# A change to a kernel

A Trainium2 kernel in raw Bass. Each change is traced through the code before it is run; then its result is given, and at the end why.

## The inputs

From the reference program:

~~~python
kernel_name = 'mk_rec_standalone_d1_rec_r8_1d18ba'
~~~

The reference program's inputs, by name, type and shape:

~~~text
r_X: int32 [2048, 39]
L0_rec_emb_table: float32 [39000, 64]
L0_rec_WQ: float32 [3, 64, 64]
L0_rec_WK: float32 [3, 64, 64]
L0_rec_WV: float32 [3, 64, 64]
L0_rec_WR: float32 [3, 64, 64]
L0_rec_W1: float32 [2496, 512]
L0_rec_b1: float32 [512]
L0_rec_W2: float32 [512, 256]
L0_rec_b2: float32 [256]
L0_rec_W3: float32 [256, 1]
L0_rec_b3: float32 [1]
L0_rec_Wlin: float32 [2496, 1]
~~~

## The kernel

This version passes the check below.

~~~python
import itertools
from contextlib import ExitStack
import concourse.bass as bass
from concourse import mybir
F32 = mybir.dt.float32
F32R = mybir.dt.float32r
I32 = mybir.dt.int32
ALU = mybir.AluOpType
ACTF = mybir.ActivationFunctionType
AX = mybir.AxisListType
def autoint(nc, X, table, WQ, WK, WV, WR, W1, b1, W2, b2, W3, b3, Wlin, out):
    BATCH, F = X.shape
    VOCAB = table.shape[0] // F
    D = table.shape[1]
    L = WQ.shape[0]
    H = 2
    DH = D // H
    N1, N2 = W1.shape[1], W2.shape[1]
    TB = 128
    TILES = BATCH // TB
    NP = TB // 2
    UP = 8
    C = UP * F
    UL = NP // UP
    NU = L * UL
    TOTAL = TILES * NU
    XC = NP * F
    FC = (F + 1) // 2
    LASTW = (F - 2 * (FC - 1)) * D
    BK = 4
    NB = FC // BK
    ER = 10
    HF = H * F
    FOLDS = (F - 1).bit_length()
    KR = 64 + F
    W = 512
    KC = N1 // 128
    EAT = W - TB
    G = UP
    SR = 256
    YR = HF + D
    VS = 3
    PS = 2
    XS = 5
    EXP_AT, PV_AT, NEW_AT = 1, 2, 3
    LEAD = 2
    STEPS = TOTAL + NEW_AT + 1
    L1_STEPS = FC - 1
    H1T_AT = L1_STEPS
    L2_AT = H1T_AT + 1
    NEXT = 19
    FIELDS_AT = [2, 1, 2, 1, 1, 2, 2, 2, 2, 1, 1, 1, 2, 2, 2, 2, 2, 1, 2, 2, 2, 1, 2, 1]
    FIRST_FIELDS_AT = [9] + FIELDS_AT[5:6] * 8 + FIELDS_AT[9:18]
    SHUFFLE_AT = {9: 0, 10: 1, 11: 2, 17: 3, 21: 4}
    LIN_AT = {20: 0, 22: 1, 23: 2, 0: 3, 1: 4, 2: 5, 3: 6, 4: 7}
    LIN_FROM = 20
    LAG = NU - NEXT
    GATHERED = list(itertools.accumulate(FIELDS_AT[NEXT:] + FIELDS_AT[:NEXT]))
    FIRST_GATHERED = list(itertools.accumulate(FIRST_FIELDS_AT))
    def chunk_steps(gathered, first, start):
        steps = []
        for n in range(FC):
            ready = first + next(i for i, done in enumerate(gathered) if done >= min(2 * n + 2, F)) + 1
            steps.append(max(ready, steps[-1] + 1 if steps else start))
        return steps
    CHUNK_STEPS = chunk_steps(GATHERED, -LAG, 2 - LAG)
    FIRST_CHUNK_STEPS = chunk_steps(FIRST_GATHERED, 0, 0)
    def chunk_at(s):
        if s in FIRST_CHUNK_STEPS:
            return 1, FIRST_CHUNK_STEPS.index(s)
        for t in (s // NU + 1, s // NU + 2):
            at = s - (t - 1) * NU
            if 1 < t < TILES and at in CHUNK_STEPS:
                return t, CHUNK_STEPS.index(at)
        return None
    def fields_at(s):
        if s < len(FIRST_GATHERED):
            return 1, range(FIRST_GATHERED[s] - FIRST_FIELDS_AT[s], FIRST_GATHERED[s])
        t, i = (s + LAG) // NU + 1, (s + LAG) % NU
        n = FIELDS_AT[s % NU]
        return (t, range(GATHERED[i] - n, GATHERED[i])) if 1 < t < TILES else (t, range(0))
    ctx = ExitStack()
    with ctx:
        def sb(name, shape, dt=F32):
            return ctx.enter_context(nc.sbuf_tensor(name, shape, dt))
        def bank(name):
            return ctx.enter_context(nc.psum_tensor(name, [128, W], F32))
        def sem(name):
            return ctx.enter_context(nc.semaphore(name))
        ident = sb("ident", [128, 128])
        ones_c = sb("ones_c", [128, 1])
        w_hi = sb("w_hi", [128, L, 3 * 128], F32R)
        w_lo = sb("w_lo", [128, L, 3 * 128], F32R)
        w1 = sb("w1", [128, FC, N1])
        w2 = sb("w2", [128, KC, N2])
        b1_b = sb("b1_b", [128, N1])
        b2_b = sb("b2_b", [128, N2])
        w3_b = sb("w3_b", [128, N2])
        b3_b = sb("b3_b", [128, 1])
        wl_in = sb("wl_in", [F, 2, D])
        wl = sb("wl", [128, F])
        idx_in = sb("idx_in", [128, TILES, F], I32)
        f_off = sb("f_off", [128, F], I32)
        idx_t = sb("idx_t", [128, 2, F], I32)
        emb = sb("emb", [128, ER, 2 * D])
        embT = sb("embT", [128, 2, FC, TB])
        xs = sb("xs", [128, L + 1, XC])
        x_hi = sb("x_hi", [128, XS, C], F32R)
        x_lo = sb("x_lo", [128, XS, C], F32R)
        w_all = embT[:, 1].rearrange("q c b -> q (c b)")[:, 0:L * (3 * 128 + D)].rearrange("q (l c) -> q l c", l=L)
        yv = sb("yv", [128, L, UP, YR])
        v_sb = sb("v_sb", [KR, VS, H, G, DH])
        v_x = sb("v_x", [KR, VS, G, DH])
        mx = sb("mx", [KR, G, H])
        sd = sb("sd", [KR, G, H, F])
        pe_sb = sb("pe_sb", [KR, G, H, F])
        den = sb("den", [KR, G, H])
        rd = sb("rd", [KR, G, H])
        pn = sb("pn", [KR, PS, G, H, 64])
        pt = sb("pt", [KR, G, 2, F])
        red = sb("red", [128, TILES * NP])
        w_in = red[0:D, 0:2 * L * D].rearrange("q (k d) -> q k d", d=D)
        wT = red[0:D, 2 * L * D:4 * L * D].rearrange("q (k d) -> q k d", d=D)
        h1 = sb("h1", [128, N1])
        h1T = sb("h1T", [128, KC, 128])
        h2 = sb("h2", [128, N2])
        h2w = sb("h2w", [128, N2])
        dnn = sb("dnn", [128, TILES])
        att_o = sb("att_o", [128, TILES])
        dnn_o = sb("dnn_o", [128, TILES])
        tot = sb("tot", [128, TILES])
        y_out = sb("y_out", [TILES, 128])
        X0, X1, Ob, Mb = (bank(n) for n in ("X0", "X1", "Ob", "Mb"))
        XB = [X0, X1]
        SV = ctx.enter_context(nc.psum_tensor("SV", [128, 4 * W], F32))
        sv_regions = SV[0:KR, :].rearrange("q (g w) -> q g w", w=SR)
        sv_scores = sv_regions[:, :, 0:HF].rearrange("q g (h f) -> q g h f", f=F)
        sv_values = sv_regions[:, :, HF:HF + D].rearrange("q g (h c) -> q h g c", c=DH)
        ld_w = sem("ld_w")
        ld_i = sem("ld_i")
        ld_d = sem("ld_d")
        pre_pool = sem("pre_pool")
        pre_dve = sem("pre_dve")
        pre_pe = sem("pre_pe")
        weights_ready = sem("weights_ready")
        idx_ready = sem("idx_ready")
        idx_copied = sem("idx_copied")
        gathered = [sem(f"gathered{k}") for k in range(2 * ER)]
        first_tr_ps = sem("first_tr_ps")
        first_embT = sem("first_embT")
        tr_ps = sem("tr_ps")
        embT_ready = sem("embT_ready")
        shuffled = sem("shuffled")
        l1_ps = sem("l1_ps")
        h1_ready = sem("h1_ready")
        h1T_ps = sem("h1T_ps")
        h1T_ready = sem("h1T_ready")
        l2_ps = sem("l2_ps")
        h2_ready = sem("h2_ready")
        h2w_ready = sem("h2w_ready")
        lin_step = sem("lin_step")
        red_done = sem("red_done")
        red_last = sem("red_last")
        dchain = sem("dchain")
        xh_ready = sem("xh_ready")
        xl_ready = sem("xl_ready")
        y_ps = sem("y_ps")
        y_ready = sem("y_ready")
        sv_ps = sem("sv_ps")
        v_ready = sem("v_ready")
        v_moved = [sem(f"v_moved{k}") for k in range(VS)]
        mx_ready = sem("mx_ready")
        sd_ready = sem("sd_ready")
        e_ready = sem("e_ready")
        den_ready = sem("den_ready")
        rd_ready = sem("rd_ready")
        pn_ready = sem("pn_ready")
        t_ps = sem("t_ps")
        pt_ready = sem("pt_ready")
        o_ps = sem("o_ps")
        x_new = sem("x_new")
        fin_pe = sem("fin_pe")
        fin_dve = sem("fin_dve")
        fin_act = sem("fin_act")
        stored = sem("stored")
        LD_W = 16 * (2 + 2 * L + 2 * L + 2)
        LD_D = 16 * 7
        block = ctx.enter_context(nc.Block())
        def regions(j):
            return slice(j * (G // 2), (j + 1) * (G // 2))
        def landed(eng, t, f):
            at = f % (2 * ER)
            eng.wait_ge(gathered[at], 16 * (t * len(range(at, F, 2 * ER)) + f // (2 * ER) + 1))
        def chunk_count(t, n):
            return (t - 1) * FC + n + 1
        def layer_of(u):
            return (u % NU) // UL
        def tile_step(s):
            return s // NU, s % NU
        def layer_cols(u):
            return slice((u % UL) * C, (u % UL + 1) * C)
        def x_pair(u, e, p):
            at = (u % UL) * C + p * F
            return xs[64 * e:64 * e + D, layer_of(u), at:at + F]
        def at_least(eng, semaphore, value):
            if value > 0:
                eng.wait_ge(semaphore, value)
        @block.sync
        def _(sp):
            sp.dma_start(idx_in[:], X.rearrange("(t p) f -> p t f", p=TB)).then_inc(ld_i, 16)
            sp.dma_start(w_in[:, 0:L, :], WQ.rearrange("l d c -> d l c")).then_inc(ld_w, 16)
            sp.dma_start(w_in[:, L:2 * L, :], WK.rearrange("l d c -> d l c")).then_inc(ld_w, 16)
            sp.wait_ge(pre_pool, 1)
            for l in range(L):
                for e in range(2):
                    lo = 64 * e
                    sp.dma_start(w_all[lo:lo + D, l, 256 + lo:256 + lo + D], WR[l]).then_inc(ld_w, 16)
                    sp.dma_start(w_all[lo:lo + D, l, 384:384 + D], WV[l]).then_inc(ld_w, 16)
            for e in range(2):
                sp.dma_start(wl_in[:, e, :], Wlin.rearrange("(f d) o -> f (d o)", f=F)).then_inc(ld_w, 16)
            sp.dma_start(w1[:, 0:FC - 1, :],
                         W1[0:(FC - 1) * 128, :].rearrange("(c p) n -> p c n", p=128)).then_inc(ld_d, 16)
            sp.dma_start(w1[0:LASTW, FC - 1, :], W1[(FC - 1) * 128:, :]).then_inc(ld_d, 16)
            sp.dma_start(w2[:], W2.rearrange("(c p) n -> p c n", p=128)).then_inc(ld_d, 16)
            sp.dma_start(b1_b[:], b1[None, :].to_broadcast([128, N1])).then_inc(ld_d, 16)
            sp.dma_start(b2_b[:], b2[None, :].to_broadcast([128, N2])).then_inc(ld_d, 16)
            sp.dma_start(w3_b[:], W3.rearrange("n o -> o n").to_broadcast([128, N2])).then_inc(ld_d, 16)
            sp.dma_start(b3_b[:], b3[None, :].to_broadcast([128, 1])).then_inc(ld_d, 16)
            for u in range(TOTAL):
                sp.wait_ge(v_ready, u + 1)
                for b in range(2):
                    lo, hi = 64 * b, 64 * (1 - b)
                    sp.dma_start(v_x[hi:hi + F, u % VS, :, :], v_sb[lo:lo + F, u % VS, 1 - b, :, :]).then_inc(v_moved[u % VS], 16)
            sp.wait_ge(fin_act, 1)
            sp.dma_start(out.rearrange("(t p) o -> t (p o)", p=128), y_out[:]).then_inc(stored, 16)
            sp.wait_ge(stored, 16)
        def shuffle(eng, t, k, e, odd):
            n = BK - 1 if odd and k == NB - 1 else BK
            src = embT[64 * odd:64 * odd + D, t % 2, k * BK:k * BK + n, NP * e:NP * (e + 1)]
            dst = xs[64 * e:64 * e + D, 0, :].rearrange("q (p f) -> q f p", f=F)
            f0 = 2 * BK * k + odd
            return eng.tensor_copy(dst[:, f0:f0 + 2 * (n - 1) + 1:2, :], src)
        @block.gpsimd
        def _(pool):
            nc.gpsimd.memset(w_all, 0.0).then_inc(pre_pool, 1)
            nc.gpsimd.iota(f_off[:], pattern=[[VOCAB, F]], base=0, channel_multiplier=0).then_inc(pre_pool, 1)
            nc.gpsimd.memset(ident[:], 0.0).then_inc(pre_pool, 1)
            pool.wait_ge(pre_pool, 3)
            nc.gpsimd.affine_select(out=ident[:], in_=ident[:], compare_op=ALU.not_equal, fill=1.0, base=0,
                                    pattern=[[-1, 128]], channel_multiplier=1).then_inc(pre_pool, 1)
            nc.gpsimd.memset(pn[:], 0.0).then_inc(pre_pool, 1)
            def gather(t, f):
                n = f // 2
                if f == 0:
                    nc.gpsimd.tensor_copy(idx_t[:, t % 2, :], idx_in[:, t, :]).then_inc(idx_copied, 1)
                    pool.wait_ge(idx_copied, t + 1)
                before = t * FC + n - ER
                if f % 2 == 0 and 0 <= before < FC:
                    pool.wait_ge(first_tr_ps, before // BK + 1)
                elif f % 2 == 0 and before >= FC:
                    pool.wait_ge(tr_ps, before - FC + 1)
                nc.gpsimd.indirect_dma_start(
                    out=emb[:, n % ER, f % 2 * D:(f % 2 + 1) * D], out_offset=None, in_=table,
                    in_offset=bass.IndirectOffsetOnAxis(ap=idx_t[:, t % 2, f:f + 1], axis=0),
                ).then_inc(gathered[f % (2 * ER)], 16)
            def shuffle_for(t, k):
                pool.wait_ge(embT_ready, (t - 1) * FC + BK * (k + 1))
                pool.wait_ge(sv_ps, 2 * ((t - 1) * NU + UL))
                pool.wait_ge(xl_ready, (t - 1) * NU + UL)
                for e in range(2):
                    for odd in range(2):
                        pool.wait_ge(shuffled, t * NB * 4 + k * 4 + e * 2 + odd)
                        shuffle(nc.gpsimd, t, k, e, odd).then_inc(shuffled, 1)
                pool.wait_ge(shuffled, t * NB * 4 + k * 4 + 4)
            def lin(t, k):
                n_steps = (t * UL + k) * FOLDS
                pool.wait_ge(x_new, t * NU + (L - 1) * UL + k + 1)
                prod = xs[:, L, k * C:(k + 1) * C].rearrange("p (n f) -> p n f", f=F)
                nc.gpsimd.tensor_tensor(prod, prod, wl[:, None, :].to_broadcast([128, UP, F]),
                                        ALU.mult).then_inc(lin_step, 1)
                n, done = F, 1
                while n > 1:
                    half = (n + 1) // 2
                    pool.wait_ge(lin_step, n_steps + done)
                    at = t * NP + k * UP
                    dst = red[:, at:at + UP] if n == 2 else prod[:, :, 0:n - half]
                    a, b = prod[:, :, 0:n - half], prod[:, :, half:n]
                    if n == 2:
                        a, b = a.rearrange("p n o -> p (n o)"), b.rearrange("p n o -> p (n o)")
                    nc.gpsimd.tensor_tensor(dst, a, b, ALU.add).then_inc(red_done if n == 2 else lin_step, 1)
                    n, done = half, done + 1
                pool.wait_ge(red_done, t * UL + k + 1)
            pool.wait_ge(idx_ready, 1)
            for f in range(F):
                gather(0, f)
            pool.wait_ge(first_tr_ps, NB)
            for s in range(TOTAL):
                t, ts = tile_step(s)
                at_least(pool, o_ps, s - PV_AT)
                for f in fields_at(s)[1]:
                    gather(fields_at(s)[0], f)
                shuffles = ts in SHUFFLE_AT and t + 1 < TILES
                lin_tile = t if ts >= LIN_FROM else t - 1
                lins = ts in LIN_AT and lin_tile >= 0
                if shuffles or lins:
                    for back in range(min(4, s + 1)):
                        for f in fields_at(s - back)[1]:
                            landed(pool, fields_at(s - back)[0], f)
                if shuffles:
                    shuffle_for(t + 1, SHUFFLE_AT[ts])
                if lins:
                    lin(lin_tile, LIN_AT[ts])
            for k in range(LIN_AT[0], UL - 1):
                lin(TILES - 1, k)
        @block.tensor
        def _(pe):
            pe.wait_ge(pre_pool, 5)
            pe.wait_ge(ld_w, LD_W)
            for k in range(2 * L):
                nc.tensor.transpose(X0[0:D, k * D:(k + 1) * D], w_in[:, k, :], ident[0:D, 0:D])
            nc.tensor.transpose(X1[0:128, 0:F], wl_in[:].rearrange("f e d -> f (e d)"),
                                ident[0:F, 0:F]).then_inc(pre_pe, 1)
            pe.wait_ge(pre_dve, 1)
            for l in range(L):
                for h in range(H):
                    for e in range(2):
                        last = nc.tensor.matmul([Ob, Mb][h][64 * e:64 * e + D, l * D:(l + 1) * D],
                                                wT[DH * h:DH * (h + 1), L + l, :],
                                                wT[DH * h:DH * (h + 1), l, :], start=True, stop=True)
            last.then_inc(pre_pe, 1)
            pe.wait_ge(weights_ready, 1)
            pe.wait_ge(ld_d, LD_D)
            def first_embedding(k):
                at_least(pe, first_embT, k)
                for c in range(BK):
                    n = k * BK + c
                    w = LASTW if n == FC - 1 else 128
                    for f in range(2 * n, min(2 * n + 2, F)):
                        landed(pe, 0, f)
                    last = nc.tensor.transpose(Mb[0:w, c * 128:(c + 1) * 128], emb[:, n % ER, 0:w], ident[:])
                last.then_inc(first_tr_ps, 1)
            def embedding(t, n):
                w = LASTW if n == FC - 1 else 128
                for f in range(2 * n, min(2 * n + 2, F)):
                    landed(pe, t, f)
                at_least(pe, embT_ready, chunk_count(t, n) - 1)
                nc.tensor.transpose(Ob[0:w, EAT:EAT + TB], emb[:, n % ER, 0:w], ident[:]).then_inc(tr_ps, 1)
            def dense(t, s):
                if s < L1_STEPS:
                    if s == 0:
                        at_least(pe, h2_ready, t)
                    for n in ([0, 1] if s == 0 else [s + 1]):
                        w = LASTW if n == FC - 1 else 128
                        last = nc.tensor.matmul(Mb[:], embT[0:w, t % 2, n, :], w1[0:w, n, :],
                                                start=(n == 0), stop=(n == FC - 1))
                    if s == L1_STEPS - 1:
                        last.then_inc(l1_ps, 1)
                elif s == H1T_AT:
                    pe.wait_ge(h1_ready, t + 1)
                    for c in range(KC):
                        last = nc.tensor.transpose(Mb[:, c * 128:(c + 1) * 128], h1[:, c * 128:(c + 1) * 128], ident[:])
                    last.then_inc(h1T_ps, 1)
                elif s < L2_AT + 2:
                    pe.wait_ge(h1T_ready, t + 1)
                    for c in range((s - L2_AT) * (KC // 2), (s - L2_AT + 1) * (KC // 2)):
                        last = nc.tensor.matmul(Mb[:, 0:N2], h1T[:, c, :], w2[:, c, :], start=(c == 0), stop=(c == KC - 1))
                    if s == L2_AT + 1:
                        last.then_inc(l2_ps, 1)
            def product(out_ps, l, at, slot):
                nc.tensor.matmul(out_ps, w_hi[:, l, at:at + 128], x_lo[:, slot, :], start=True, stop=False)
                nc.tensor.matmul(out_ps, w_lo[:, l, at:at + 128], x_hi[:, slot, :], start=False, stop=False)
                return nc.tensor.matmul(out_ps, w_hi[:, l, at:at + 128], x_hi[:, slot, :], start=False, stop=True)
            def transposes(u, j):
                for g in range(G // 2):
                    last = nc.tensor.transpose(XB[j][0:KR, g * 128:g * 128 + KR],
                                               pn[:, u % PS, j * (G // 2) + g, :, :].rearrange("q h f -> q (h f)")[:, 0:KR],
                                               ident[0:KR, 0:KR])
                last.then_inc(t_ps, 1)
            def scores(u):
                l = layer_of(u)
                for j in range(2):
                    if j == 0:
                        at_least(pe, v_ready, u)
                    for pp in range(2):
                        for e, b in ((0, 0), (1, 1), (0, 1), (1, 0)):
                            p = 4 * j + 2 * pp + b
                            at = ((2 * j + e) * 2 + pp) * SR
                            last = nc.tensor.matmul(SV[64 * b:64 * b + F, at:at + YR], x_pair(u, e, p),
                                                    yv[64 * e:64 * e + D, l, p, :],
                                                    start=True, stop=True, skip_group_check=True)
                    last.then_inc(sv_ps, 1)
            def attended(u):
                pe.wait_ge(v_moved[u % VS], 32 * (u // VS + 1))
                for p in range(UP):
                    j, pp, b = p // 4, p % 4 // 2, p % 2
                    if p % 4 == 0:
                        pe.wait_ge(pt_ready, 2 * u + j + 1)
                    for e in range(2):
                        g = (2 * j + e) * 2 + pp
                        for h in range(H):
                            lo, po = 64 * h, 64 * e + DH * h
                            v = v_sb[lo:lo + F, u % VS, h, g, :] if b == h else v_x[lo:lo + F, u % VS, g, :]
                            last = nc.tensor.matmul(Ob[po:po + DH, p * F:(p + 1) * F], v, pt[lo:lo + F, g, b, :],
                                                    start=False, stop=True, skip_group_check=True)
                last.then_inc(o_ps, 1)
            for k in range(NB):
                first_embedding(k)
            pe.wait_ge(first_embT, NB)
            for s in range(STEPS):
                t, ts = tile_step(s)
                u = s - PV_AT
                if s < TOTAL:
                    pe.wait_ge(xl_ready, s + 1)
                    for h in range(H):
                        at_least(pe, pt_ready, 2 * (u - 1) + h + 1)
                        product(XB[h][:, 0:C], layer_of(s), h * 128, s % XS).then_inc(y_ps, 1)
                    dense(t, ts)
                at_least(pe, x_new, min(u, TOTAL))
                if chunk_at(s):
                    embedding(*chunk_at(s))
                if 0 <= u < TOTAL:
                    if chunk_at(s - 1):
                        pe.wait_ge(embT_ready, chunk_count(*chunk_at(s - 1)))
                    product(Ob[:, 0:C], layer_of(u), 256, u % XS)
                    pe.wait_ge(pn_ready, u + 1)
                    for j in range(2):
                        pe.wait_ge(y_ready, min(2 * s + j + 1, 2 * TOTAL))
                        transposes(u, j)
                if s < TOTAL:
                    pe.wait_ge(y_ready, 2 * s + 2)
                    scores(s)
                if 0 <= u < TOTAL:
                    attended(u)
            pe.wait_ge(red_done, TILES * UL - 1)
            pe.wait_ge(red_last, 1)
            for t in range(TILES):
                for e in range(2):
                    lo = 64 * e
                    last = nc.tensor.matmul(X0[lo:lo + NP, t:t + 1], red[lo:lo + D, t * NP:(t + 1) * NP],
                                            ones_c[lo:lo + D, :], start=True, stop=True)
            last.then_inc(fin_pe, 1)
            pe.wait_ge(fin_dve, 2)
            nc.tensor.transpose(X1[0:TILES, 0:128], tot[:], ident[:]).then_inc(fin_pe, 1)
        @block.scalar
        def _(act):
            def first_embedding(k):
                act.wait_ge(first_tr_ps, k + 1)
                n = BK - 1 if k == NB - 1 else BK
                last = nc.scalar.copy(embT[:, 0, k * BK:k * BK + n, :].rearrange("q c b -> q (c b)"), Mb[:, 0:n * 128])
                if n < BK:
                    last = nc.scalar.copy(embT[0:LASTW, 0, k * BK + n, :], Mb[0:LASTW, n * 128:])
                last.then_inc(first_embT, 1)
            def evacuate_embedding(t, n):
                w = LASTW if n == FC - 1 else 128
                act.wait_ge(tr_ps, chunk_count(t, n))
                nc.scalar.copy(embT[0:w, t % 2, n, :], Ob[0:w, EAT:EAT + TB]).then_inc(embT_ready, 1)
            def split_high(u):
                if u % NU < UL:
                    act.wait_ge(shuffled, (u // NU + 1) * NB * 4)
                else:
                    act.wait_ge(x_new, u - UL + 1)
                at_least(act, o_ps, u - XS + 1)
                nc.scalar.copy(x_hi[:, u % XS, :], xs[:, layer_of(u), layer_cols(u)]).then_inc(xh_ready, 1)
            act.wait_ge(weights_ready, 1)
            for k in range(NB):
                first_embedding(k)
            for u in range(LEAD):
                split_high(u)
            for s in range(STEPS):
                t, ts = tile_step(s)
                u = s - NEW_AT
                if 0 <= u < TOTAL:
                    act.wait_ge(o_ps, u + 1)
                    if layer_of(u) == L - 1:
                        at_least(act, red_done, (u // NU - 1) * UL + u % UL + 1)
                    nc.scalar.activation(xs[:, layer_of(u) + 1, layer_cols(u)], Ob[:, 0:C], ACTF.Relu).then_inc(x_new, 1)
                if chunk_at(s - 1):
                    evacuate_embedding(*chunk_at(s - 1))
                if s + LEAD < TOTAL:
                    split_high(s + LEAD)
                if s < TOTAL:
                    at_least(act, sv_ps, 2 * s)
                    for h in range(H):
                        act.wait_ge(y_ps, 2 * s + h + 1)
                        nc.scalar.copy(yv[:, layer_of(s), :, h * F:(h + 1) * F],
                                       XB[h][:, 0:C].rearrange("q (p f) -> q p f", f=F)).then_inc(y_ready, 1)
                u = s - EXP_AT
                if 0 <= u < TOTAL:
                    at_least(act, pn_ready, u)
                    act.wait_ge(sd_ready, 2 * u + 2)
                    nc.scalar.activation(pe_sb[:], sd[:], ACTF.Exp).then_inc(e_ready, 1)
                    at_least(act, o_ps, u - VS + 1)
                    nc.scalar.copy(v_sb[:, u % VS, :, :, :], sv_values).then_inc(v_ready, 1)
                if s < TOTAL and ts == H1T_AT:
                    act.wait_ge(h1T_ps, t + 1)
                    nc.scalar.activation(h1T[:].rearrange("q k b -> q (k b)"), Mb[:], ACTF.Relu).then_inc(h1T_ready, 1)
                u = s - PV_AT
                if 0 <= u < TOTAL:
                    at_least(act, o_ps, u)
                    for j in range(2):
                        act.wait_ge(t_ps, 2 * u + j + 1)
                        nc.scalar.copy(pt[:, j * (G // 2):(j + 1) * (G // 2), :, :].rearrange("q g b f -> q (g b) f"),
                                       XB[j][0:KR, :].rearrange("q (n f) -> q n f", f=64)[:, :, 0:F]).then_inc(pt_ready, 1)
            act.wait_ge(fin_pe, 2)
            nc.scalar.activation(y_out[:], X1[0:TILES, 0:128], ACTF.Sigmoid).then_inc(fin_act, 1)
        @block.vector
        def _(dve):
            nc.vector.memset(SV[:], 0.0)
            nc.vector.memset(ones_c[:], 1.0)
            dve.wait_ge(ld_i, 16)
            dve.wait_ge(pre_pool, 2)
            nc.vector.tensor_tensor(idx_in[:], idx_in[:],
                                    f_off[:, None, :].to_broadcast([128, TILES, F]), ALU.add).then_inc(idx_ready, 1)
            dve.wait_ge(pre_pe, 1)
            nc.vector.tensor_copy(wl[:], X1[:, 0:F])
            nc.vector.tensor_copy(red[0:D, 2 * L * D:4 * L * D], X0[0:D, 0:2 * L * D]).then_inc(pre_dve, 1)
            for l in range(L):
                nc.vector.tensor_copy(yv[:, l, :, HF:YR], w_all[:, l:l + 1, 384:384 + D].to_broadcast([128, UP, D]))
            dve.wait_ge(pre_pe, 2)
            for e in range(2):
                lo = 64 * e
                for h in range(H):
                    last = nc.vector.tensor_copy(
                        w_all[lo:lo + D, :, h * 128 + lo:h * 128 + lo + D],
                        [Ob, Mb][h][lo:lo + D, 0:L * D].rearrange("q (l d) -> q l d", l=L))
            last.then_inc(dchain, 1)
            dve.wait_ge(dchain, 1)
            nc.vector.tensor_copy(w_hi[:], w_all[:, :, 0:384]).then_inc(dchain, 1)
            dve.wait_ge(dchain, 2)
            nc.vector.tensor_tensor(w_lo[:], w_all[:, :, 0:384], w_hi[:], ALU.subtract).then_inc(weights_ready, 1)
            dve.wait_ge(ld_d, LD_D)
            def split_low(u):
                dve.wait_ge(xh_ready, u + 1)
                nc.vector.tensor_tensor(x_lo[:, u % XS, :], xs[:, layer_of(u), layer_cols(u)], x_hi[:, u % XS, :],
                                        ALU.subtract).then_inc(xl_ready, 1)
            for k in range(NB):
                dve.wait_ge(first_embT, k + 1)
                for e in range(2):
                    for odd in range(2):
                        shuffle(nc.vector, 0, k, e, odd).then_inc(shuffled, 1)
            for u in range(LEAD):
                split_low(u)
            for s in range(TOTAL):
                t, ts = tile_step(s)
                for j in range(2):
                    dve.wait_ge(sv_ps, 2 * s + j + 1)
                    nc.vector.tensor_reduce(mx[:, regions(j), :], sv_scores[:, regions(j)], AX.X, ALU.max).then_inc(mx_ready, 1)
                at_least(dve, e_ready, s)
                for j in range(2):
                    gs = regions(j)
                    dve.wait_ge(mx_ready, 2 * s + j + 1)
                    nc.vector.tensor_tensor(sd[:, gs], sv_scores[:, gs],
                                            mx[:, gs, :, None].to_broadcast([KR, G // 2, H, F]),
                                            ALU.subtract).then_inc(sd_ready, 1)
                if s + LEAD < TOTAL:
                    split_low(s + LEAD)
                dve.wait_ge(e_ready, s + 1)
                nc.vector.tensor_reduce(den[:], pe_sb[:], AX.X, ALU.add).then_inc(den_ready, 1)
                dve.wait_ge(den_ready, s + 1)
                nc.vector.reciprocal(rd[:], den[:]).then_inc(rd_ready, 1)
                dve.wait_ge(rd_ready, s + 1)
                at_least(dve, t_ps, 2 * (s - PS + 1))
                nc.vector.tensor_tensor(pn[:, s % PS, :, :, 0:F], pe_sb[:], rd[:, :, :, None].to_broadcast([KR, G, H, F]),
                                        ALU.mult).then_inc(pn_ready, 1)
                if ts == H1T_AT - 2:
                    dve.wait_ge(l1_ps, t + 1)
                    nc.vector.tensor_tensor(h1[:], Mb[:], b1_b[:], ALU.add).then_inc(h1_ready, 1)
                if ts == L2_AT:
                    dve.wait_ge(l2_ps, t + 1)
                    nc.vector.tensor_tensor(h2[:], Mb[:, 0:N2], b2_b[:], ALU.add).then_inc(h2_ready, 1)
                if ts == L2_AT + 1:
                    dve.wait_ge(h2_ready, t + 1)
                    nc.vector.scalar_tensor_tensor(out=h2w[:], in0=h2[:], scalar=0.0, in1=w3_b[:],
                                                   op0=ALU.max, op1=ALU.mult).then_inc(h2w_ready, 1)
                    dve.wait_ge(h2w_ready, t + 1)
                    nc.vector.tensor_reduce(dnn[:, t:t + 1], h2w[:], AX.X, ALU.add)
            dve.wait_ge(x_new, TOTAL)
            prod = xs[:, L, XC - C:].rearrange("p (n f) -> p n f", f=F)
            nc.vector.tensor_tensor(prod, prod, wl[:, None, :].to_broadcast([128, UP, F]), ALU.mult).then_inc(dchain, 1)
            dve.wait_ge(dchain, 3)
            nc.vector.tensor_reduce(red[:, TILES * NP - UP:], prod, AX.X, ALU.add).then_inc(red_last, 1)
            dve.wait_ge(fin_pe, 1)
            nc.vector.tensor_scalar(att_o[:], X0[:, 0:TILES], 0.0, None, ALU.max)
            nc.vector.tensor_scalar(dnn_o[:], dnn[:], b3_b[:, 0:1], 0.0, ALU.add, ALU.max).then_inc(fin_dve, 1)
            dve.wait_ge(fin_dve, 1)
            nc.vector.tensor_tensor(tot[:], att_o[:], dnn_o[:], ALU.add).then_inc(fin_dve, 1)
_INS = ["r_X", "L0_rec_emb_table", "L0_rec_WQ", "L0_rec_WK", "L0_rec_WV", "L0_rec_WR", "L0_rec_W1", "L0_rec_b1",
        "L0_rec_W2", "L0_rec_b2", "L0_rec_W3", "L0_rec_b3", "L0_rec_Wlin"]
def kernel(**inputs):
    import numpy as np
    import concourse.bacc as bacc
    from concourse.bass_utils import run_bass_kernel_spmd
    nc = bacc.Bacc("TRN2", target_bir_lowering=False, num_devices=1)
    arrays, args = {}, []
    for name in _INS:
        a = np.ascontiguousarray(inputs[name])
        arrays[name] = a
        args.append(nc.dram_tensor(name, a.shape, mybir.dt.from_np(a.dtype), kind="ExternalInput").ap())
    out = nc.dram_tensor("y", (inputs["r_X"].shape[0], 1), F32, kind="ExternalOutput").ap()
    autoint(nc, *args, out)
    r = run_bass_kernel_spmd(nc, [arrays], core_ids=[0])
    return r.results[0]["y"]
~~~

## The check

Each version is built for the chip and then run in the instruction-level simulator with its race detector on. The run must end, and the outputs must be finite and agree with the reference within bounds. A version can fail by a data race, a semaphore race, a deadlock, NaN or inf, wrong values, a read of memory that it has not written, or a refusal by the build. The simulator fills memory that was never written with NaN and refuses most reads of bytes that still belong to an earlier tile. The race detector takes semaphore waits and drains, with what follows from them, as order. Queue order serves between TensorE's matmuls and transposes, except in the row-tile case below; on another engine it does not order a compute instruction's write after an earlier compute instruction's read, whatever the distance. It also counts as data races, when nothing orders them, two engines on one PSUM bank and 32-partition quadrant, reads included; two matmuls from different row tiles of one tiling mode into one bank and quadrant; and two Pool instructions in which different Q7 cores both read or both write the same 16 partitions, the cores being counted from each operand's start partition. A wait on an engine's compute instruction covers its earlier compute instructions. Most reads of SBUF or PSUM bytes last written under another tensor's name are refused, padding included.

## Change 1, to the kernel above

~~~diff
--- before.py
+++ after.py
@@ -48,12 +48,10 @@
     L1_STEPS = FC - 1
     H1T_AT = L1_STEPS
     L2_AT = H1T_AT + 1
-    NEXT = 19
-    FIELDS_AT = [2, 1, 2, 1, 1, 2, 2, 2, 2, 1, 1, 1, 2, 2, 2, 2, 2, 1, 2, 2, 2, 1, 2, 1]
-    FIRST_FIELDS_AT = [9] + FIELDS_AT[5:6] * 8 + FIELDS_AT[9:18]
-    SHUFFLE_AT = {9: 0, 10: 1, 11: 2, 17: 3, 21: 4}
-    LIN_AT = {20: 0, 22: 1, 23: 2, 0: 3, 1: 4, 2: 5, 3: 6, 4: 7}
-    LIN_FROM = 20
+    NEXT = 17
+    FIELDS_AT = [2, 2, 2, 2, 2, 2, 2, 2, 1, 2, 0, 2, 0, 2, 2, 0, 2, 2, 2, 0, 2, 2, 2, 2]
+    FIRST_FIELDS_AT = [10] + 9 * [2] + [1, 2, 1, 2, 2, 1, 2]
+    SHUFFLE_AT = {8: 0, 10: 1, 12: 2, 15: 3, 19: 4}
     LAG = NU - NEXT
     GATHERED = list(itertools.accumulate(FIELDS_AT[NEXT:] + FIELDS_AT[:NEXT]))
     FIRST_GATHERED = list(itertools.accumulate(FIRST_FIELDS_AT))
@@ -104,7 +102,8 @@
         idx_t = sb("idx_t", [128, 2, F], I32)
         emb = sb("emb", [128, ER, 2 * D])
         embT = sb("embT", [128, 2, FC, TB])
-        xs = sb("xs", [128, L + 1, XC])
+        xs = sb("xs", [128, L, XC])
+        prod = sb("prod", [128, C])
         x_hi = sb("x_hi", [128, XS, C], F32R)
         x_lo = sb("x_lo", [128, XS, C], F32R)
         w_all = embT[:, 1].rearrange("q c b -> q (c b)")[:, 0:L * (3 * 128 + D)].rearrange("q (l c) -> q l c", l=L)
@@ -158,9 +157,8 @@
         l2_ps = sem("l2_ps")
         h2_ready = sem("h2_ready")
         h2w_ready = sem("h2w_ready")
-        lin_step = sem("lin_step")
-        red_done = sem("red_done")
-        red_last = sem("red_last")
+        lin_mult = sem("lin_mult")
+        lin_sum = sem("lin_sum")
         dchain = sem("dchain")
         xh_ready = sem("xh_ready")
         xl_ready = sem("xl_ready")
@@ -197,6 +195,10 @@
             return (u % NU) // UL
         def tile_step(s):
             return s // NU, s % NU
+        def outputs(u):
+            return u // NU * (NU - UL) + min(u % NU + 1, NU - UL)
+        def last_outputs(u):
+            return u // NU * UL + max(u % NU + 1 - (NU - UL), 0)
         def layer_cols(u):
             return slice((u % UL) * C, (u % UL + 1) * C)
         def x_pair(u, e, p):
@@ -272,24 +274,6 @@
                         pool.wait_ge(shuffled, t * NB * 4 + k * 4 + e * 2 + odd)
                         shuffle(nc.gpsimd, t, k, e, odd).then_inc(shuffled, 1)
                 pool.wait_ge(shuffled, t * NB * 4 + k * 4 + 4)
-            def lin(t, k):
-                n_steps = (t * UL + k) * FOLDS
-                pool.wait_ge(x_new, t * NU + (L - 1) * UL + k + 1)
-                prod = xs[:, L, k * C:(k + 1) * C].rearrange("p (n f) -> p n f", f=F)
-                nc.gpsimd.tensor_tensor(prod, prod, wl[:, None, :].to_broadcast([128, UP, F]),
-                                        ALU.mult).then_inc(lin_step, 1)
-                n, done = F, 1
-                while n > 1:
-                    half = (n + 1) // 2
-                    pool.wait_ge(lin_step, n_steps + done)
-                    at = t * NP + k * UP
-                    dst = red[:, at:at + UP] if n == 2 else prod[:, :, 0:n - half]
-                    a, b = prod[:, :, 0:n - half], prod[:, :, half:n]
-                    if n == 2:
-                        a, b = a.rearrange("p n o -> p (n o)"), b.rearrange("p n o -> p (n o)")
-                    nc.gpsimd.tensor_tensor(dst, a, b, ALU.add).then_inc(red_done if n == 2 else lin_step, 1)
-                    n, done = half, done + 1
-                pool.wait_ge(red_done, t * UL + k + 1)
             pool.wait_ge(idx_ready, 1)
             for f in range(F):
                 gather(0, f)
@@ -300,18 +284,11 @@
                 for f in fields_at(s)[1]:
                     gather(fields_at(s)[0], f)
                 shuffles = ts in SHUFFLE_AT and t + 1 < TILES
-                lin_tile = t if ts >= LIN_FROM else t - 1
-                lins = ts in LIN_AT and lin_tile >= 0
-                if shuffles or lins:
+                if shuffles:
                     for back in range(min(4, s + 1)):
                         for f in fields_at(s - back)[1]:
                             landed(pool, fields_at(s - back)[0], f)
-                if shuffles:
                     shuffle_for(t + 1, SHUFFLE_AT[ts])
-                if lins:
-                    lin(lin_tile, LIN_AT[ts])
-            for k in range(LIN_AT[0], UL - 1):
-                lin(TILES - 1, k)
         @block.tensor
         def _(pe):
             pe.wait_ge(pre_pool, 5)
@@ -415,7 +392,11 @@
                         at_least(pe, pt_ready, 2 * (u - 1) + h + 1)
                         product(XB[h][:, 0:C], layer_of(s), h * 128, s % XS).then_inc(y_ps, 1)
                     dense(t, ts)
-                at_least(pe, x_new, min(u, TOTAL))
+                if 0 < u <= TOTAL:
+                    if layer_of(u - 1) == L - 1:
+                        pe.wait_ge(lin_mult, last_outputs(u - 1))
+                    else:
+                        pe.wait_ge(x_new, outputs(u - 1))
                 if chunk_at(s):
                     embedding(*chunk_at(s))
                 if 0 <= u < TOTAL:
@@ -431,8 +412,7 @@
                     scores(s)
                 if 0 <= u < TOTAL:
                     attended(u)
-            pe.wait_ge(red_done, TILES * UL - 1)
-            pe.wait_ge(red_last, 1)
+            pe.wait_ge(lin_sum, TILES * UL)
             for t in range(TILES):
                 for e in range(2):
                     lo = 64 * e
@@ -458,7 +438,7 @@
                 if u % NU < UL:
                     act.wait_ge(shuffled, (u // NU + 1) * NB * 4)
                 else:
-                    act.wait_ge(x_new, u - UL + 1)
+                    act.wait_ge(x_new, outputs(u - UL))
                 at_least(act, o_ps, u - XS + 1)
                 nc.scalar.copy(x_hi[:, u % XS, :], xs[:, layer_of(u), layer_cols(u)]).then_inc(xh_ready, 1)
             act.wait_ge(weights_ready, 1)
@@ -469,10 +449,8 @@
             for s in range(STEPS):
                 t, ts = tile_step(s)
                 u = s - NEW_AT
-                if 0 <= u < TOTAL:
+                if 0 <= u < TOTAL and layer_of(u) < L - 1:
                     act.wait_ge(o_ps, u + 1)
-                    if layer_of(u) == L - 1:
-                        at_least(act, red_done, (u // NU - 1) * UL + u % UL + 1)
                     nc.scalar.activation(xs[:, layer_of(u) + 1, layer_cols(u)], Ob[:, 0:C], ACTF.Relu).then_inc(x_new, 1)
                 if chunk_at(s - 1):
                     evacuate_embedding(*chunk_at(s - 1))
@@ -540,6 +518,18 @@
                         shuffle(nc.vector, 0, k, e, odd).then_inc(shuffled, 1)
             for u in range(LEAD):
                 split_low(u)
+            def weighted(u):
+                dve.wait_ge(o_ps, u + 1)
+                at_least(dve, lin_sum, last_outputs(u) - 1)
+                nc.vector.scalar_tensor_tensor(out=prod[:].rearrange("q (p f) -> q p f", f=F),
+                                               in0=Ob[:, 0:C].rearrange("q (p f) -> q p f", f=F), scalar=0.0,
+                                               in1=wl[:, None, :].to_broadcast([128, UP, F]),
+                                               op0=ALU.max, op1=ALU.mult).then_inc(lin_mult, 1)
+            def summed(u):
+                dve.wait_ge(lin_mult, last_outputs(u))
+                at = u // NU * NP + u % UL * UP
+                nc.vector.tensor_reduce(red[:, at:at + UP], prod[:].rearrange("q (p f) -> q p f", f=F),
+                                        AX.X, ALU.add).then_inc(lin_sum, 1)
             for s in range(TOTAL):
                 t, ts = tile_step(s)
                 for j in range(2):
@@ -552,8 +542,13 @@
                     nc.vector.tensor_tensor(sd[:, gs], sv_scores[:, gs],
                                             mx[:, gs, :, None].to_broadcast([KR, G // 2, H, F]),
                                             ALU.subtract).then_inc(sd_ready, 1)
+                u = s - PV_AT
+                if u >= 0 and layer_of(u) == L - 1:
+                    weighted(u)
                 if s + LEAD < TOTAL:
                     split_low(s + LEAD)
+                if u >= 0 and layer_of(u) == L - 1:
+                    summed(u)
                 dve.wait_ge(e_ready, s + 1)
                 nc.vector.tensor_reduce(den[:], pe_sb[:], AX.X, ALU.add).then_inc(den_ready, 1)
                 dve.wait_ge(den_ready, s + 1)
@@ -574,11 +569,9 @@
                                                    op0=ALU.max, op1=ALU.mult).then_inc(h2w_ready, 1)
                     dve.wait_ge(h2w_ready, t + 1)
                     nc.vector.tensor_reduce(dnn[:, t:t + 1], h2w[:], AX.X, ALU.add)
-            dve.wait_ge(x_new, TOTAL)
-            prod = xs[:, L, XC - C:].rearrange("p (n f) -> p n f", f=F)
-            nc.vector.tensor_tensor(prod, prod, wl[:, None, :].to_broadcast([128, UP, F]), ALU.mult).then_inc(dchain, 1)
-            dve.wait_ge(dchain, 3)
-            nc.vector.tensor_reduce(red[:, TILES * NP - UP:], prod, AX.X, ALU.add).then_inc(red_last, 1)
+            for u in range(TOTAL - PV_AT, TOTAL):
+                weighted(u)
+                summed(u)
             dve.wait_ge(fin_pe, 1)
             nc.vector.tensor_scalar(att_o[:], X0[:, 0:TILES], 0.0, None, ALU.max)
             nc.vector.tensor_scalar(dnn_o[:], dnn[:], b3_b[:, 0:1], 0.0, ALU.add, ALU.max).then_inc(fin_dve, 1)
~~~

### Trace

1. Hunks in the diff's order.
- Gather schedule: `NEXT`, `FIELDS_AT`, `FIRST_FIELDS_AT` and `SHUFFLE_AT` are replaced; `LIN_AT` and `LIN_FROM` go.
- Buffers: `xs` shrinks to `[128, L, XC]`; `prod` `[128, C]` is new.
- Semaphores: `lin_step`, `red_done`, `red_last` go; `lin_mult`, `lin_sum` arrive.
- Helpers `outputs`, `last_outputs` appear.
- Pool: `lin` and its calls go.
- PE: the wait before `embedding` becomes `lin_mult` or `x_new`; the final wait is on `lin_sum`.
- ACT: `split_high` waits on `outputs(u - UL)`. The output block, with its `o_ps` wait, runs only for `layer_of(u) < L - 1`.
- DVE: `weighted` reads bank `Ob` and writes `prod`; `summed` writes `red`. The old tail is replaced by a loop over the last two units.

2. Sizes. The old and the new `FIELDS_AT` each sum to 39, so F = 39, FC = 20, NB = 5. UL = 64/8 = 8 and the lists have 24 entries, so NU = 24 and L = 3. `emb` chunks are 128 wide, so D = 64. C = 312 and EAT = 384. `wT` ends at column 4·3·64 = 768 of `red`, which has 64·TILES columns, so TILES is at least 12. New `FIRST_FIELDS_AT` is 10 + 18 + 11 = 39 over 17 entries, equal to NEXT. Space falls: `xs` loses 9984 bytes a partition and `prod` adds 1248.

3. Are the counters consistent? `outputs(15)` = 16 and `outputs(24)` = 17, so `x_new` counts 16 a tile. `last_outputs(16)` = 1, `last_outputs(23)` = 8 and `last_outputs(40)` = 9, so `lin_mult` counts 8 a tile. `split_high(8)` waits `x_new` >= `outputs(0)` = 1, and `split_high(23)` waits `outputs(15)` = 16. PE at s = 19 has u = 17 and waits `lin_mult` >= 1, given by `weighted(16)` at DVE step 18. These values agree.

4. Are the new DVE operands legal? `weighted` takes `in0` from PSUM `Ob`, `in1` from SBUF `wl`, and writes fp32 to SBUF. One PSUM tensor input is allowed. `prod` is written before `summed` reads it, behind `lin_mult`, and rewritten only behind `lin_sum` >= `last_outputs(u) - 1`. `red` still overlays `w_in` and `wT`. Their PE reads precede `pre_pe` 2, for which DVE waits. `red` is read at the end behind `lin_sum`. This part stands.

5. The removed ACT wait is next: what did `act.wait_ge(o_ps, u + 1)` order besides the Relu? Directly after it on the queue is `evacuate_embedding(*chunk_at(s - 1))`, which reads `Ob[0:w, EAT:EAT + TB]`, the bank that `attended` writes. Formerly ACT step s waited for `attended(s - 3)` before that read. Now at s = 19, u = 16, `layer_of(16)` = 2 and the block is skipped.

6. Is there a chunk at s - 1 = 18? `FIRST_GATHERED` = 10,12,14,16,18,20,22,24,26,28,29,31,32,34,36,37,39. Chunk 0 is ready at step 1, and each later chunk is at least one step on. Chunk n falls on n + 1: chunk 14 needs 30, index 11, hence ready at 12, placed at 15; chunk 17 needs 36, index 14, ready at 15, placed at 18; chunks 18 and 19 land on 19 and 20. So `chunk_at(18)` = (1, 17), and ACT step 19 evacuates it.

7. Order of that copy against `attended(16)`. PE step 18 runs `embedding(1, 17)` (`tr_ps` = 18), `product(Ob[:, 0:C], ...)`, transposes, `scores(18)`, then `attended(16)`. The last waits for `pt_ready` >= 34 and then writes `Ob[po:po + DH, ...]`. ACT step 18 ends with `at_least(act, o_ps, 16)`, `t_ps` >= 34 and the copies that bring `pt_ready` to 34. Its step 19 then goes to `act.wait_ge(tr_ps, 18)`, already met before the product. No ACT wait reaches `o_ps` 17, and no PE wait in step 18 covers this evacuation: PE waits for its `embT_ready` only at step 19. ACT may read all four quadrants of `Ob` while PE writes them. Columns 384 and up differ from columns below 312, but the Trainium skill's page "PSUM — Partial Sum Buffer" says that two engines on one bank and quadrant collide even at disjoint columns. This is an unordered pair.

8. A second pair at the same spot: `weighted(16)` at DVE step 18 waits `o_ps` >= 17 and reads `Ob[:, 0:C]`. ACT's evacuation of chunk 17 has no wait on `lin_mult`, and DVE has none on `embT_ready` or anything that follows the copy. That is ACT read against DVE read on one bank, also counted. Before the change ACT did both `Ob` reads in its own order.

9. Does the new schedule keep the chunks of tile 2 apart from those of tile 1? LAG = 24 - 17 = 7, start = 2 - 7 = -5. `GATHERED` begins 2,4,4,6,8,10, so chunk 0 is at -5, chunk 1 at -4, chunk 2 at -3. The remaining ones run up to 8, then 10, 12, 14, 15, 17, 18. Relative to tile 2 these give s = 19, 20, 21. Steps 19 and 20 are also in `FIRST_CHUNK_STEPS`, and `chunk_at` returns the tile 1 entry first. Chunks (2, 0) and (2, 1) are never transposed. With the old LAG = 5 the start was s = 21, clear of 20.

10. Consequence: at s = 21 `embedding(2, 2)` waits `embT_ready` >= `chunk_count(2, 2) - 1` = 22. Only the 20 evacuations of tile 1 have incremented it. PE would stop there for ever. Between later tiles, last step 18 and first step 19 (mod 24) do not collide.

11. Do the Pool shuffles fit? At ts = 8 `shuffle_for(t + 1, 0)` wants four chunks, long done for tile 1 by s = 8 (chunks 0 to 3 at steps 1 to 4). ts = 19 wants all 20, the last embedded at PE step 20. Pool at s = 19 waits `o_ps` >= 17 and later gathers need not precede PE step 20, so tile 1 gets through. Its `xl_ready` and `sv_ps` waits for UL units are met.

12. Weighing. Two faults hold on every schedule. The unordered `Ob` accesses occur at ACT step 19 against `attended(16)` and `weighted(16)`; the hang comes at PE step 21. The race lies earlier in execution, and the detector judges by waits, so it should be met before the stall. The forecast is a data race on PSUM bank `Ob`, with the deadlock as the close alternative if races were reported only after a finished run.

Verdict before the run: it fails with a data race (chance of passing: 2 in 100).

### Result

The version failed with a data race.

~~~text
PsumBankConflict: PSUM bank conflict (core 0): PE WRITE(Ob) and the earlier Activation READ(Ob) both use PSUM bank 2, partitions 0-31, and nothing orders them: the earlier instruction is Activation instruction #169 and engine PE is only synchronized with Activation instructions through #167.
Prior Instruction I-37206 : ACT TensorCopy wait:S[tr_ps]>=18 out=[dt.float32@embT_set+4736:[[5120, 128], [1, 128]]] in=[dt.float32@Ob_set+384:[[512, 128], [1, 128]]]  update:S[embT_ready]++1
Current Instruction I-6652 :  PE Matmult wait:S[pt_ready]>=33 out=[dt.float32@Ob_set:[[512, 32], [1, 39]]] in=[dt.float32@pt_set:[[624, 39], [1, 39]], dt.float32@v_sb_set+512:[[1536, 39], [1, 32]]] start_tensor_calc=False stop_tensor_calc=True tile_size=(64, 32) tile_position=(0, 0) 
~~~

## Trying a fix

Step 7 found it: the message's READ(Ob), tr_ps>=18, is evacuation (1, 17); its PE write, pt_ready>=33, opens attended(16). Awaiting lin_mult before last-layer evacuations orders them and step 8's pair. Steps 9 and 10 need tile 2 starting at step 21: start 4 - LAG.

~~~diff
--- before.py
+++ after.py
@@ -62,5 +62,5 @@
             steps.append(max(ready, steps[-1] + 1 if steps else start))
         return steps
-    CHUNK_STEPS = chunk_steps(GATHERED, -LAG, 2 - LAG)
+    CHUNK_STEPS = chunk_steps(GATHERED, -LAG, 4 - LAG)
     FIRST_CHUNK_STEPS = chunk_steps(FIRST_GATHERED, 0, 0)
     def chunk_at(s):
@@ -454,4 +454,6 @@
                     nc.scalar.activation(xs[:, layer_of(u) + 1, layer_cols(u)], Ob[:, 0:C], ACTF.Relu).then_inc(x_new, 1)
                 if chunk_at(s - 1):
+                    if u >= 0 and layer_of(u) == L - 1:
+                        act.wait_ge(lin_mult, last_outputs(u))
                     evacuate_embedding(*chunk_at(s - 1))
                 if s + LEAD < TOTAL:
~~~

Each such evacuation follows weighted(s - 3), hence attended(s - 3), and PE step s awaits it before its product. That DVE step needs only ACT work through s - 1, so no cycle appears. Chunks move to -3 through 12, then 14, 15, 17, 18: clear of steps 1 to 20, with every ten-slot reuse still later. The risk is a further ordering lost with the removed ACT wait or Pool code; a pass is likely. Chance of passing: 85 in 100.

The patched version passed the check.

The run confirms that the two added lines and the later start pass together; neither was run alone, and the patched version was not run on a chip. The patch cures both faults: a last-layer evacuation now waits for `weighted`, and tile 2's chunks start after tile 1's last. A wait inside `weighted` could order the two reads the other way, but the evacuation and `attended` would still need a wait between them. The forecast's "That DVE step needs only ACT work through s - 1" holds only up to `weighted`: the step's later `e_ready` wait needs the Exp of ACT step s.

## Why change 1 failed

The Trainium skill's page "PSUM — Partial Sum Buffer" gives the deciding rule: two engines may not use one bank and quadrant at once, even at disjoint columns. Before the change, ACT's own `act.wait_ge(o_ps, u + 1)` ahead of the Relu protected the evacuation, in every layer. A chip that overlaps the accesses raises `PSUM_COLLISION` and can return wrong data, so the harm is real; not run there.

The trace in hindsight. The forecast was right, and steps 5 to 7 decided it. Step 7 is false in "waits for `pt_ready` >= 34 and then writes": the j = 0 matmuls write after 33; 34 guards the second half. The first result settles the PE and ACT pair. The ACT and DVE pair of step 8 follows from the code and is not named by the message; the patched version orders it. The hang of steps 9 and 10 recounts, but no run showed it; in the patched version start -3 puts (2, 0) at step 21, after tile 1's last chunk at 20.

To carry over. When an engine's work on a PSUM bank moves to another engine and its wait goes too, list every later access to that bank on the old engine that leaned on the wait. When a schedule lag changes, check that the steps of neighbouring tiles stay disjoint.
